# A change to a kernel

A Trainium2 kernel in raw Bass. Each change is traced through the code before it is run; then its result is given, and at the end why.

## The inputs

From the reference program:

~~~python
kernel_name = 'mk_prb_d1_jaxref_r4_a749c7'
~~~

The reference program's inputs, by name, type and shape:

~~~text
L0_attn_x: float32 [8, 512, 256]
L0_attn_Wq: float32 [256, 1024]
L0_attn_Wk: float32 [256, 1024]
L0_attn_Wv: float32 [256, 1024]
L0_attn_proj: float32 [64, 64]
L0_attn_Wo: float32 [1024, 256]
L0_attn_bo: float32 [256]
L0_ffn_g1: float32 [256]
L0_ffn_g2: float32 [256]
L0_ffn_wq: float32 [256, 256]
L0_ffn_wk: float32 [256, 64]
L0_ffn_wv: float32 [256, 64]
L0_ffn_wo: float32 [256, 256]
L0_ffn_gate: float32 [256, 4]
L0_ffn_w1: float32 [4, 256, 768]
L0_ffn_w2: float32 [4, 768, 256]
L0_ffn_w3: float32 [4, 256, 768]
~~~

## The kernel

This version passes the check below. Parts that the changes do not touch are left out, as marked.

~~~python
from contextlib import ExitStack
import concourse.bass as bass
from concourse import mybir
F32 = mybir.dt.float32
F32R = mybir.dt.float32r
BF16 = mybir.dt.bfloat16
ALU = mybir.AluOpType
ACT = mybir.ActivationFunctionType
AX = mybir.AxisListType.X
P = 128
B, S, D = 8, 512, 256
NJ = S // P
KT = D // P
LN_EPS = 1e-5
RMS_EPS = 1.1920928955078125e-07
LIN_EPS = 1e-6
NH, NKV, HD = 16, 4, 16
NU = NH // 2
NQ = NH // 4
PARTS_Q = ((0, 0), (16, 1), (48, 0))
PARTS_K = ((0, 0), (16, 0), (48, 1))
SHIFT_ROW = 32
P_OFF = (0, 512, 1024, 896)
# ... lines 24 to 29 stand in the diff
    def __init__(self, sem, per):
        self.sem, self.per, self.b, self.k = sem, per, 0, 0
    def start(self, b):
        self.b, self.k = b, 0
    def link(self, eng, ins):
        self.k += 1
        assert self.k <= self.per, "more steps than counted"
        ins.then_inc(self.sem, 1)
        eng.wait_ge(self.sem, self.b * self.per + self.k)
    def end(self):
        assert self.k == self.per, (self.k, self.per)
def first(b):
    return isinstance(b, int) and b == 0
def mm3(nc, out, lh, ll, rh, rl, start, stop):
    nc.tensor.matmul(out, lh, rh, start=start, stop=False)
    nc.tensor.matmul(out, lh, rl, start=False, stop=False)
    return nc.tensor.matmul(out, ll, rh, start=False, stop=stop)
def softmax_attention(nc, x, g1, wq, wk, wv, wo, ident_d, mask_d, cos_d, sin_d, qk_d, y2_d):
# ... lines 48 to 50 left out
    with ExitStack() as ctx:
        def sb(name, shape, dt=F32):
            return ctx.enter_context(nc.sbuf_tensor(name, shape, dt))
        def sem(name):
            return ctx.enter_context(nc.semaphore(name))
        ident = sb("ident", [P, P])
# ... lines 57 to 62 left out
        WQ, WK, WV = 2 * D, 4 * 64, NKV * HD
        wA = [sb(f"wA{i}", [P, KT, WQ + WK + WV], F32R) for i in range(2)]
# ... lines 65 to 81 left out
        qs = [sb(f"qs{i}", [P, NU, S], F32R) for i in range(2)]
# ... lines 83 to 93 left out
        ps = ctx.enter_context(nc.psum_tensor("ps", [P, 8, 512], F32))
        FRONT, MAXB, EXPB, PVB, TAILB = 0, 1, 4, 6, 7
        consts_loaded = sem("consts_loaded")
        weights_loaded = sem("weights_loaded")
        pool_prep = Steps(sem("pool_prep_step"), 1)
        dve_prep = Steps(sem("dve_prep_step"), 3)
        weights_ready = sem("weights_ready")
        zeros_ready = sem("zeros_ready")
# ... lines 102 to 106 left out
        ln_steps = Steps(sem("ln_step"), 6)
# ... lines 108 to 111 left out
        parts_steps = Steps(sem("parts_step"), 6)
# ... lines 113 to 183 left out
        def load_stacks(sp, f, e, par, half):
# ... lines 185 to 188 left out
            elif first(f):
                sp.wait_ge(zeros_ready, 1)
            if half == 0:
                sp.wait_ge(parts_stored, 16 * 3 * (f + 1))
            sp.dma_start(q[SHIFT_ROW:SHIFT_ROW + 65:64, us, :],
                         zrow[:].broadcast_to([2, NU // 2, S])).then_inc(stacked[half], 16)
# ... lines 195 to 201 left out
        def pe_part(pe, f, m, e, t, par):
            for what, n, k in order(f, m, e, t):
                if what == "front":
                    bank = ps[:, FRONT, :]
# ... lines 206 to 251 left out
                elif what == "exp":
# ... lines 253 to 257 left out
                    at = 0
# ... lines 259 to 266 left out
                elif what == "pv":
# ... lines 268 to 272 left out
                    for i in range(NJ):
                        w = S - i * P
                        for s in range(4):
                            last = nc.tensor.matmul(ps[32 * s:32 * s + 32, PVB, i * P:], v32[1 - par][:, i, n, :],
                                                    prob[:, n % 2, s, P_OFF[i]:P_OFF[i] + w],
                                                    start=(i == 0), stop=(i == NJ - 1),
                                                    tile_position=(0, 32 * s))
# ... lines 280 to 305 left out
        def act_part(act, f, m, e, t, par):
            for what, n, k in order(f, m, e, t):
                if what == "front" and n < KT:
                    act.wait_ge(front_psum, NF * f + n + 1)
                    nc.scalar.copy(xrT[0][:, n, :], ps[:, FRONT, :]).then_inc(front_hi, 1)
# ... lines 311 to 324 left out
                elif what == "pv":
# ... lines 326 to 328 left out
                    nc.scalar.copy(oT[:, n % 2, :], ps[:, PVB, :]).then_inc(pv_evac, 1)
                elif what == "tail" and n < KT:
                    act.wait_ge(tail_psum, NT * t + n + 1)
                    nc.scalar.copy(o2T[0][:, n, :], ps[:, TAILB, :]).then_inc(tail_hi, 1)
        def dve_part(dve, f, m, e, t, par):
# ... lines 334 to 338 left out
            for what, n, k in order(f, m, e, t):
                bank = ps[:, FRONT, :]
                if what == "stats":
# ... lines 342 to 354 left out
                    nc.vector.tensor_scalar(vin[:, 1, :], vt[:], RMS_EPS, None, ALU.add).then_inc(stats_ready, 1)
                elif what == "rows":
# ... lines 357 to 359 left out
                    for j in range(NJ):
                        nc.vector.tensor_scalar(xr[:, j, :], x_sb[:, j, :], mv[:, j, 0:1], sc[:, j:j + 1],
                                                ALU.subtract, ALU.mult).then_inc(xr_ready, 1)
                elif what == "front":
                    if n < KT:
                        dve.wait_ge(front_hi, KT * f + n + 1)
                        nc.vector.tensor_tensor(xrT[1][:, n, :], bank, xrT[0][:, n, :].bitcast(F32),
                                                ALU.subtract).then_inc(front_evac, 1)
                    elif n < 8:
# ... lines 369 to 372 left out
                        nc.vector.tensor_tensor((rs if rot else rc)[:, T, :], bank, (sin if rot else cos)[:],
                                                ALU.mult).then_inc(front_evac, 1)
# ... lines 375 to 394 left out
                elif what == "ot":
                    dve.wait_ge(ot_psum, NQ * e + n + 1)
                    o = ps[:, TAILB, :].rearrange("p (j s c) -> p j s c", j=NJ, s=4)
                    nc.vector.reciprocal(rsum[:], o[:, :, :, HD]).then_inc(ot_recip, 1)
                    dve.wait_ge(ot_recip, NQ * e + n + 1)
                    nc.vector.tensor_tensor(on2[:, :, n * 64:(n + 1) * 64].rearrange("p j (s c) -> p j s c", s=4),
                                            o[:, :, :, 0:HD], rsum[:].unsqueeze(3).broadcast_to([P, NJ, 4, HD]),
                                            ALU.mult).then_inc(ot_evac, 1)
                elif what == "tail":
                    if n < KT:
                        dve.wait_ge(tail_hi, KT * t + n + 1)
                        nc.vector.tensor_tensor(o2T[1][:, n, :], ps[:, TAILB, :], o2T[0][:, n, :].bitcast(F32),
                                                ALU.subtract).then_inc(tail_evac, 1)
# ... lines 408 to 414 left out
        def pool_part(pool, f, m, e, t, par):
            if f is None:
                return
            if not first(f):
# ... lines 419 to 424 left out
            for T in range(3):
                pool.wait_ge(front_evac, NF * f + 2 * T + 4)
                if T == 0 and not first(f):
                    pool.wait_ge(parts_stored, 16 * 3 * f)
                parts_steps.link(pool, nc.gpsimd.tensor_tensor(qk[:, 0, T, :], rc[:, T, :], rs[:, T, :], ALU.add))
                parts_steps.link(pool, nc.gpsimd.tensor_tensor(rc[:, T, :], rc[:, T, :], rs[:, T, :], ALU.add))
                nc.gpsimd.tensor_tensor(qk[:, 1, T, :], rc[:, T, :], qk[:, 0, T, :].bitcast(F32),
                                        ALU.subtract).then_inc(parts_ready, 1)
            parts_steps.end()
# ... lines 434 to 447 left out
        def _(sp):
            sp.dma_start(ident[:], ident_d).then_inc(consts_loaded, 16)
            sp.dma_start(mask, mask_d).then_inc(consts_loaded, 16)
            sp.dma_start(cos[:], cos_d).then_inc(consts_loaded, 16)
            sp.dma_start(sin[:], sin_d).then_inc(consts_loaded, 16)
            sp.dma_start(g1c[:], g1.rearrange("(k p) -> p k", p=P), allow_slow_non_contiguous=True).then_inc(consts_loaded, 16)
            sp.dma_start(raw[:, :, 0:D], wq.rearrange("(k p) n -> p k n", p=P)).then_inc(weights_loaded, 16)
            sp.dma_start(raw[:, :, D:D + WV], wk.rearrange("(k p) n -> p k n", p=P)).then_inc(weights_loaded, 16)
            sp.dma_start(raw[:, :, D + WV:D + 2 * WV], wv.rearrange("(k p) n -> p k n", p=P)).then_inc(weights_loaded, 16)
# ... lines 457 to 460 left out
        def _(pe):
            pe.wait_ge(consts_loaded, 16 * 5)
            nc.tensor.transpose(ps[:, TAILB, 0:P], mask, ident[:]).then_inc(mask_turned, 1)
            pe.wait_ge(weights_ready, 2)
            pe.wait_ge(zeros_ready, 1)
# ... lines 466 to 470 left out
        def _(pool):
            nc.gpsimd.memset(mhalf[:], -0.5)
            for i in range(2):
                nc.gpsimd.memset(v32[i][:], 0.0)
                nc.gpsimd.memset(qs[i][:].bitcast(F32), 0.0)
                nc.gpsimd.memset(kp[i][:].bitcast(F32), 0.0)
            nc.gpsimd.memset(negm[:], 0.0)
            pool_prep.link(pool, nc.gpsimd.memset(zrow[:], 0.0))
            for i in range(2):
                last = nc.gpsimd.memset(v32[i][:, :, :, HD:HD + 1], 1.0)
            last.then_inc(zeros_ready, 1)
            program(pool, pool_part)
        @block.vector
        def _(dve):
            dve.wait_ge(consts_loaded, 16 * 5)
            nc.vector.tensor_copy(identb[:], ident[:])
# ... lines 487 to 490 left out
            for kt in range(KT):
                ins = nc.vector.tensor_scalar(raw[:, kt, 0:D + 2 * WV], raw[:, kt, 0:D + 2 * WV],
                                              g1c[:, kt:kt + 1], None, ALU.mult)
            dve_prep.link(dve, ins)
# ... lines 495 to 498 left out
            for kt in range(KT):
                qv = raw[:, kt, 0:D].rearrange("p (h c) -> p h c", c=HD)
                kv = raw[:, kt, D:D + WV].rearrange("p (h c) -> p h c", c=HD)
                nc.vector.tensor_copy(hi[:, kt, 0:D], raw[:, kt, 0:D])
                nc.vector.tensor_copy(hi[:, kt, WQ + WK:], raw[:, kt, D + WV:D + 2 * WV])
                for src, at, n in ((qv, D, D), (kv, WQ + P, WV), (kv, WQ + P + WV, WV)):
                    dst = hi[:, kt, at:at + n].rearrange("p (h c) -> p h c", c=HD)
                    nc.vector.tensor_scalar(dst[:, :, 0:8], src[:, :, 8:16], -1.0, None, ALU.mult)
                    nc.vector.tensor_copy(dst[:, :, 8:16], src[:, :, 0:8])
                for at in (WQ, WQ + WV):
                    nc.vector.tensor_copy(hi[:, kt, at:at + WV], raw[:, kt, D:D + WV])
            dve_prep.link(dve, nc.vector.tensor_copy(wO[0][:], on2[:, 0:KT, :]))
            for kt in range(KT):
                h32 = hi[:, kt, :].bitcast(F32)
                qv = raw[:, kt, 0:D].rearrange("p (h c) -> p h c", c=HD)
                kv = raw[:, kt, D:D + WV].rearrange("p (h c) -> p h c", c=HD)
                for src, at, n in ((raw[:, kt, 0:D], 0, D), (raw[:, kt, D:D + WV], WQ, WV),
                                   (raw[:, kt, D:D + WV], WQ + WV, WV), (raw[:, kt, D + WV:D + 2 * WV], WQ + WK, WV)):
                    nc.vector.tensor_tensor(lo[:, kt, at:at + n], src, h32[:, at:at + n], ALU.subtract)
                for src, at, n in ((qv, D, D), (kv, WQ + P, WV), (kv, WQ + P + WV, WV)):
                    dst = lo[:, kt, at:at + n].rearrange("p (h c) -> p h c", c=HD)
                    h = h32[:, at:at + n].rearrange("p (h c) -> p h c", c=HD)
                    nc.vector.scalar_tensor_tensor(out=dst[:, :, 0:8], in0=src[:, :, 8:16], scalar=-1.0, in1=h[:, :, 0:8],
                                                   op0=ALU.mult, op1=ALU.subtract)
                    nc.vector.tensor_tensor(dst[:, :, 8:16], src[:, :, 0:8], h[:, :, 8:16], ALU.subtract)
            dve_prep.link(dve, nc.vector.tensor_tensor(wO[1][:], on2[:, 0:KT, :], wO[0][:].bitcast(F32), ALU.subtract))
            dve.wait_ge(zeros_ready, 1)
# ... lines 526 to 531 left out
def linear_attention(nc, x, wq, wk, wv, proj, wo, bo, ident_d, sel_d, y2_d, z_d, r1_d):
# ... lines 533 to 535 left out
    with ExitStack() as ctx:
        def sb(name, shape, dt=F32):
            return ctx.enter_context(nc.sbuf_tensor(name, shape, dt))
        def sem(name):
            return ctx.enter_context(nc.semaphore(name))
        ident = sb("ident2", [P, P])
# ... lines 542 to 544 left out
        WQ, WK, WV = ([sb(f"{n}{i}", [P, KT, INNER], F32R) for i in range(2)] for n in ("WQ", "WK", "WV"))
# ... lines 546 to 550 left out
        vin = sb("vin2", [P, NJ])
        inv = sb("inv2", [P, NJ])
        xb = sb("xb", [P, NJ, D])
# ... lines 554 to 576 stand in the diff
        turned = sem("w_turned")
        turned_copied = sem("w_turned_copied")
        folded = sem("w_folded")
        hi_made = sem("w_hi_made")
        lo_made = sem("w_lo_made")
# ... lines 582 to 587 stand in the diff
        stats_ready = sem("stats2_ready")
        roots_ready = sem("roots2_ready")
        ln_steps = Steps(sem("ln2_step"), 2)
# ... lines 591 to 593 left out
        xb_ready = sem("xb_ready")
        ring_psum = sem("ring_psum")
        t_hi = sem("t_hi")
# ... lines 597 to 610 stand in the diff
        qs_hi = sem("qs_hi")
        qs_lo = sem("qs_lo")
        kw_psum = sem("kw_psum")
        kw_hi = sem("kw_hi")
        kw_lo = sem("kw_lo")
        y_psum = sem("y_psum")
        y_evac = sem("y_evac")
# ... lines 618 to 625 stand in the diff
            if u < 0:
                eng.wait_ge(ring_evac_dve, NRD * base + KT + u + 1)
            elif u < 16 and u % 4 >= 2:
                eng.wait_ge(ring_evac_act, NRA * base + 2 * (u // 4) + u % 4 - 1)
            elif u < 16:
# ... lines 631 to 633 left out
        def pe_turn(pe, n):
            for kt in range(KT):
                if not first(n):
# ... lines 637 to 639 left out
                for j in range(NJ):
                    last = nc.tensor.transpose(ps[:, RING + kt, j * P:(j + 1) * P], xn[:, j, kt * P:(kt + 1) * P], ident[:])
                last.then_inc(ring_psum, 1)
        def pe_out(pe, e, j):
            if j == 0:
                pe.wait_ge(qs_lo, NP_ * (e + 1))
                pe.wait_ge(kw_lo, NKW * (e + 1))
            elif j == 2:
                pe.wait_ge(y_evac, 2 * e + 1)
            for p in range(NP_):
                l = [QS[i][:, p, j * P:(j + 1) * P] for i in range(2)]
# ... lines 651 to 661 stand in the diff
            if p < 2:
                pe.wait_ge(kw_lo, NKW * (e + 1) - 1 + p)
            else:
                pe.wait_ge(qs_ready, NP_ * e + p - 1)
            nc.tensor.matmul(ps[:, DB + p % 2, :], SEL[:, p, :], rdT[:], start=True, stop=True).then_inc(spread_psum, 1)
        def pe_part(pe, b, n):
            pe.wait_ge(ring_evac_dve, NRD * b + KT)
            for u in range(16):
                j, w, half = u // 4, (WK, WK, WV, WV)[u % 4], u % 2
                ring_free(pe, b, u)
                for kt in range(KT):
                    l = [xnT[i][:, kt, j * P:(j + 1) * P] for i in range(2)]
                    r = [w[i][:, kt, half * 512:(half + 1) * 512] for i in range(2)]
                    last = mm3(nc, ps[:, RING + u % 2, :], *l, *r, kt == 0, kt == KT - 1)
# ... lines 676 to 686 stand in the diff
                ring_free(pe, b, 16 + p)
                for kt in range(KT):
                    l = [WQ[i][:, kt, p * P:(p + 1) * P] for i in range(2)]
                    last = mm3(nc, ps[:, RING + p % 2, :], *l, xnT[0][:, kt, :], xnT[1][:, kt, :], kt == 0, kt == KT - 1)
                last.then_inc(ring_psum, 1)
            def kw(i):
                if i == 0:
                    pe.wait_ge(kv_lo, 2 * (b + 1))
                if i >= 2:
                    pe.wait_ge(kw_lo, NKW * b + i - 1)
                elif not first(b):
                    pe.wait_ge(qs_ready, NP_ * b - 1 + i)
                for a in range(2):
                    p = 2 * i + a
                    last = mm3(nc, ps[:, DB + i % 2, a * D:(a + 1) * D], KV[0][:, p, :], KV[1][:, p, :],
                               WO[0][:, p, :], WO[1][:, p, :], True, True)
                last.then_inc(kw_psum, 1)
# ... lines 704 to 737 stand in the diff
                pe_out(pe, e, j)
        def act_turn(act, n):
# ... lines 740 to 755 stand in the diff
                    if not first(b):
# ... lines 757 to 780 stand in the diff
            for j in range(NJ):
                last = nc.vector.bn_stats(st[:, j, :], xn[:, j, :])
            ln_steps.link(dve, last)
# ... lines 784 to 786 left out
            ln_steps.link(dve, last)
            nc.vector.tensor_scalar(vin[:], mv[:, :, 1:2].rearrange("p j o -> p (j o)"), LN_EPS, None,
                                    ALU.add).then_inc(stats_ready, 1)
            ln_steps.end()
        def dve_xn(dve, n):
            dve.wait_ge(roots_ready, n + 1)
            for j in range(NJ):
                nc.vector.tensor_scalar(xn[:, j, :], xn[:, j, :], mv[:, j, 0:1], inv[:, j:j + 1],
                                        ALU.subtract, ALU.mult).then_inc(xn_ready, 1)
        def dve_r1(dve, n):
            dve.wait_ge(xn_ready, NJ * (n + 1))
            dve.wait_ge(y2_loaded, 16 * (n + 1))
            nc.vector.tensor_tensor(r1[:], r1[:], xn[:], ALU.add).then_inc(r1_ready, 1)
        def dve_turn(dve, n):
            for kt in range(KT):
                dve.wait_ge(t_hi, KT * n + kt + 1)
                nc.vector.tensor_tensor(xnT[1][:, kt, :], ps[:, RING + kt, :], xnT[0][:, kt, :].bitcast(F32),
                                        ALU.subtract).then_inc(ring_evac_dve, 1)
        def dve_z(dve, e, i):
            dve.wait_ge(y_psum, NJ * e + 2 * i + 2)
            dve.wait_ge(xb_ready, e + 1)
            nc.vector.tensor_tensor(xb[:, 2 * i:2 * i + 2, :], ps[:, YB, :].rearrange("p (j d) -> p j d", j=2),
                                    xb[:, 2 * i:2 * i + 2, :], ALU.add).then_inc(y_evac, 1)
        def dve_scale(dve, e, p):
            dve.wait_ge(spread_psum, NP_ * e + p + 1)
# ... lines 812 to 818 stand in the diff
            for j in range(NJ):
                for h in range(2):
                    dve.wait_ge(ring_psum, NR * b + KT + 4 * j + h + 1)
                    nc.vector.tensor_scalar(kf[:, j, h * 512:(h + 1) * 512], ps[:, RING + h, :], 0.0, LIN_EPS,
                                            ALU.max, ALU.add).then_inc(ring_evac_dve, 1)
# ... lines 824 to 834 stand in the diff
                    dve.wait_ge(den_psum, b)
                dve.wait_ge(ring_psum, NR * b + KT + 16 + p + 1)
                nc.vector.tensor_scalar(qf[:, p, :], ps[:, RING + p % 2, :], 0.0, LIN_EPS,
                                        ALU.max, ALU.add).then_inc(ring_evac_dve, 1)
            def kw(i):
                dve.wait_ge(kw_hi, NKW * b + i + 1)
                nc.vector.tensor_tensor(KW[1][:, 2 * i:2 * i + 2, :], ps[:, DB + i % 2, :].rearrange("p (a d) -> p a d", a=2),
# ... lines 842 to 871 stand in the diff
                dve_z(dve, e, i)
        def pool_norm(pool, n):
            pool.wait_ge(stats_ready, n + 1)
            nc.gpsimd.tensor_tensor(inv[:], vin[:], mhalf[:], ALU.pow).then_inc(roots_ready, 1)
        def pool_bias(pool, b):
            pool.wait_ge(xb_loaded, 16 * (b + 1))
            nc.gpsimd.tensor_tensor(xb[:], xb[:], bob[:].unsqueeze(1).broadcast_to([P, NJ, D]),
                                    ALU.add).then_inc(xb_ready, 1)
        def pool_load(pool, n):
            if not first(n):
# ... lines 882 to 884 left out
        def pool_part(pool, b, n):
            if n is not None:
                pool_load(pool, n)
            if not first(b):
# ... lines 889 to 892 left out
        def pool_low(pool, e):
            for p in range(NP_):
                pool.wait_ge(qs_hi, NP_ * e + p + 1)
                nc.gpsimd.tensor_tensor(QS[1][:, p, :], qs[:, p % NQR, :], QS[0][:, p, :].bitcast(F32),
                                        ALU.subtract).then_inc(qs_lo, 1)
        def sync_load(sp, n):
            if not first(n):
                sp.wait_ge(r1_stored, 16 * n)
            sp.dma_start(r1[:], y2_v[n]).then_inc(y2_loaded, 16)
        def sync_part(sp, b, n):
# ... lines 903 to 906 left out
            if not first(b):
# ... lines 908 to 917 left out
            part(eng, B - 1, None)
        block = ctx.enter_context(nc.Block())
        @block.sync
# ... lines 921 to 933 stand in the diff
            sync_load(sp, 0)
            program(sp, sync_part)
# ... lines 936 to 939 left out
        def _(pe):
            pe.wait_ge(consts_loaded, 16 * 5)
            for i in range(2):
                pe.wait_ge(w_loaded, 16 * 4)
                for p in range(NP_):
                    for kt in range(KT):
                        c = p * D + kt * P
                        last = nc.tensor.transpose(ps[:, c // 512, c % 512:c % 512 + P],
                                                   kf[:, 2 * i + kt, p * P:(p + 1) * P], ident[:])
# ... lines 949 to 952 left out
                for kt in range(KT):
                    for p in range(NP_):
                        c = p * P
                        last = nc.tensor.matmul(ps[:, 4 + 2 * kt + c // 512, c % 512:c % 512 + P],
                                                qf[:, p // 2, (p % 2) * D + kt * P:(p % 2) * D + (kt + 1) * P], pblk[:],
# ... lines 958 to 964 stand in the diff
            pe_finish(pe, B - 1)
# ... lines 966 to 972 stand in the diff
                act.wait_ge(turned, i + 1)
                if i:
                    act.wait_ge(folded, 1)
                nc.scalar.copy(qf[:, 0:4, :], ps[:, 0:4, :]).then_inc(turned_copied, 1)
                act.wait_ge(folded, i + 1)
                for kt in range(KT):
                    nc.scalar.copy(w[0][:, kt, :].rearrange("p (b n) -> p b n", b=2),
# ... lines 980 to 986 stand in the diff
        @block.gpsimd
        def _(pool):
            nc.gpsimd.memset(pblk[:], 0.0).then_inc(pblk_zero, 1)
            nc.gpsimd.memset(mhalf[:], -0.5).then_inc(mhalf_ready, 1)
            pool.wait_ge(mhalf_ready, 1)
# ... lines 992 to 999 stand in the diff
            program(pool, pool_part)
# ... lines 1001 to 1018 stand in the diff
                    last = nc.vector.tensor_tensor(w[1][:, kt, :].rearrange("p (b n) -> p b n", b=2),
                                                   ps[:, 4 + 2 * kt:6 + 2 * kt, :],
                                                   w[0][:, kt, :].rearrange("p (b n) -> p b n", b=2).bitcast(F32),
                                                   ALU.subtract)
# ... lines 1023 to 1029 left out
def experts(nc, g2, gate, w1, w2, w3, ident_d, z_d, r1_d, out):
# ... lines 1031 to 1033 left out
    with ExitStack() as ctx:
        def sb(name, shape, dt=F32):
            return ctx.enter_context(nc.sbuf_tensor(name, shape, dt))
        def sem(name):
            return ctx.enter_context(nc.semaphore(name))
        ident = sb("ident3", [P, P])
# ... lines 1040 to 1068 left out
        ps = ctx.enter_context(nc.psum_tensor("ps3", [P, 8, 512], F32))
        YB = 4
        consts_loaded = sem("consts3_loaded")
        w_loaded = [sem(f"w3_loaded{i}") for i in range(3)]
        hi_steps = Steps(sem("w3_hi"), 3 * NE)
        w_split = sem("w3_split")
        gate_steps0 = Steps(sem("gate_prep"), 2)
        zeros_ready = sem("zeros3_ready")
        r1_loaded = sem("r1_loaded")
        z_loaded = sem("z_loaded")
        n_steps = Steps(sem("norm3_step"), 3)
# ... lines 1080 to 1087 left out
        gate_steps = Steps(sem("gate_step"), 10)
# ... lines 1089 to 1100 left out
        def pe_turn(pe, n):
            if not first(n):
                pe.wait_ge(h_ready, NH_ * n)
            pe.wait_ge(xf_ready, NJ * (n + 1))
            for kt in range(KT):
                for j in range(NJ):
                    last = nc.tensor.transpose(ps[:, kt, j * P:(j + 1) * P], xf[:, j, kt * P:(kt + 1) * P], ident[:])
# ... lines 1108 to 1116 left out
        def pe_part(pe, b, n):
            def hidden(i):
# ... lines 1119 to 1121 left out
                elif i == 1:
# ... lines 1123 to 1125 left out
                for w, bank in ((W1, 2 * (i % 2)), (W3, 2 * (i % 2) + 1)):
                    for kt in range(KT):
                        l = [w[h][:, e, kt, m * P:(m + 1) * P] for h in range(2)]
                        last = mm3(nc, ps[:, bank, :], *l, xfT[0][:, kt, :], xfT[1][:, kt, :], kt == 0, kt == KT - 1)
                last.then_inc(ab_psum, 1)
            def down(i):
                e, m = divmod(i, NM)
                pe.wait_ge(h_lo, NH_ * b + i + 1)
                if m == 0 and not (first(b) and e == 0):
                    pe.wait_ge(y_evac, NE * b + e)
                for j in range(NJ):
                    l = [hT[h][:, i % NHR, j * P:(j + 1) * P] for h in range(2)]
                    last = mm3(nc, ps[:, YB + j, 0:D], *l, W2[0][:, e, m, :], W2[1][:, e, m, :], m == 0, m == NM - 1)
# ... lines 1139 to 1149 left out
        def act_turn(act, n):
            for kt in range(KT):
                act.wait_ge(xt_psum, KT * n + kt + 1)
                nc.scalar.copy(xfT[0][:, kt, :], ps[:, kt, :]).then_inc(xt_hi, 1)
# ... lines 1154 to 1156 left out
        def act_part(act, b, n):
            for i in range(NH_ + 1):
# ... lines 1159 to 1165 left out
                if i:
# ... lines 1167 to 1172 left out
                    nc.scalar.copy(hT[0][:, k % NHR, :], h32[:, k % 2, :]).then_inc(h_hi, 1)
# ... lines 1174 to 1176 left out
        def dve_norm(dve, n):
# ... lines 1178 to 1188 left out
            nc.vector.scalar_tensor_tensor(out=ms[:], in0=ms[:], scalar=RMS_EPS, in1=var,
                                           op0=ALU.add, op1=ALU.add).then_inc(ms_ready, 1)
# ... lines 1191 to 1194 left out
            for j in range(NJ):
                nc.vector.tensor_scalar(xf[:, j, :], r1[:, j, :], inv[:, j:j + 1], None, ALU.mult).then_inc(xf_ready, 1)
        def dve_turn(dve, n):
            for kt in range(KT):
                dve.wait_ge(xt_hi, KT * n + kt + 1)
                nc.vector.tensor_tensor(xfT[1][:, kt, :], ps[:, kt, :], xfT[0][:, kt, :].bitcast(F32),
                                        ALU.subtract).then_inc(xt_lo, 1)
        def dve_gate(dve, n):
# ... lines 1203 to 1209 left out
            nc.vector.tensor_tensor(lg[:], lg[:], wide(lmax[:]), ALU.subtract).then_inc(lmax_ready, 1)
# ... lines 1211 to 1228 left out
            nc.vector.tensor_tensor(comb[:], comb[:], wide(lsum[:]), ALU.mult).then_inc(comb_ready, 1)
            s.end()
        comb_ready = sem("comb_ready")
        def dve_part(dve, b, n):
            def weigh(e):
# ... lines 1234 to 1239 left out
                for j in range(NJ):
                    last = nc.vector.scalar_tensor_tensor(out=acc[:, j, :], in0=ps[:, YB + j, 0:D], scalar=comb[:, j, e:e + 1],
                                                          in1=acc[:, j, :], op0=ALU.mult, op1=ALU.add)
                last.then_inc(y_evac, 1)
            for i in range(NH_):
# ... lines 1245 to 1247 left out
                elif not first(b):
                    dve.wait_ge(h_lo, NH_ * b - 1 + i)
                nc.vector.tensor_tensor(h32[:, i % 2, :], sl[:, i % 2, :], ps[:, 2 * (i % 2) + 1, :],
                                        ALU.mult).then_inc(h_ready, 1)
# ... lines 1252 to 1263 left out
        def pool_part(pool, b, n):
            if n is not None:
                pool_load(pool, n)
            for i in range(NH_):
                pool.wait_ge(h_hi, NH_ * b + i + 1)
                nc.gpsimd.tensor_tensor(hT[1][:, i % NHR, :], h32[:, i % 2, :], hT[0][:, i % NHR, :].bitcast(F32),
                                        ALU.subtract).then_inc(h_lo, 1)
# ... lines 1271 to 1274 left out
        def pool_acc(pool, n):
            pool.wait_ge(z_loaded, 16 * (n + 1))
            pool.wait_ge(r1_loaded, 16 * (n + 1))
            nc.gpsimd.tensor_tensor(acc, acc, r1, ALU.add).then_inc(acc_ready, 1)
        def pool_load(pool, n):
            if not first(n):
# ... lines 1281 to 1299 left out
        def _(sp):
            sp.dma_start(ident[:], ident_d).then_inc(consts_loaded, 16)
            sp.dma_start(g2c[:], g2.rearrange("(k p) -> p k", p=P), allow_slow_non_contiguous=True).then_inc(consts_loaded, 16)
            sp.dma_start(graw[:], gate.rearrange("(k p) e -> p k e", p=P)).then_inc(consts_loaded, 16)
# ... lines 1304 to 1313 left out
        def _(pe):
            pe.wait_ge(consts_loaded, 16 * 3)
# ... lines 1316 to 1325 left out
        def _(pool):
            nc.gpsimd.memset(mhalf[:], -0.5).then_inc(zeros_ready, 1)
            pool.wait_ge(zeros_ready, 1)
# ... lines 1329 to 1334 left out
        def _(dve):
            nc.vector.memset(over[:], 0.0)
            dve.wait_ge(consts_loaded, 16 * 3)
            for kt in range(KT):
                last = nc.vector.tensor_scalar(G[0][:, kt, :], graw[:, kt, :], g2c[:, kt:kt + 1], None, ALU.mult)
            gate_steps0.link(dve, last)
            for kt in range(KT):
                last = nc.vector.scalar_tensor_tensor(out=G[1][:, kt, :], in0=graw[:, kt, :], scalar=g2c[:, kt:kt + 1],
                                                      in1=G[0][:, kt, :].bitcast(F32), op0=ALU.mult, op1=ALU.subtract)
            gate_steps0.link(dve, last)
            for i, (e, k) in enumerate(CH):
                dve.wait_ge(w_loaded[i % 3], 16 * (i // 3 + 1))
                if k < 2:
                    w = (W1, W3)[k]
                    src = chunk(i).rearrange("p (k n) -> p k n", n=HID)
                    for kt in range(KT):
                        last = nc.vector.tensor_scalar(w[0][:, e, kt, :], src[:, kt, :], g2c[:, kt:kt + 1], None, ALU.mult)
                    hi_steps.link(dve, last)
                    for kt in range(KT):
                        last = nc.vector.scalar_tensor_tensor(out=w[1][:, e, kt, :], in0=src[:, kt, :],
                                                              scalar=g2c[:, kt:kt + 1], in1=w[0][:, e, kt, :].bitcast(F32),
                                                              op0=ALU.mult, op1=ALU.subtract)
                else:
                    src = chunk(i).rearrange("p (k n) -> p k n", n=D)
                    hi_steps.link(dve, nc.vector.tensor_copy(W2[0][:, e, :, :], src))
                    last = nc.vector.tensor_tensor(W2[1][:, e, :, :], src, W2[0][:, e, :, :].bitcast(F32), ALU.subtract)
# ... lines 1361 to 1368 left out
def build(nc, t, out):
# ... lines 1370 to 1373 left out
    softmax_attention(nc, t['L0_attn_x'], t['L0_ffn_g1'], t['L0_ffn_wq'], t['L0_ffn_wk'], t['L0_ffn_wv'],
                      t['L0_ffn_wo'], t['ident'], t['mask'], t['cos'], t['sin'], qk_d, y2_d)
    linear_attention(nc, t['L0_attn_x'], t['L0_attn_Wq'], t['L0_attn_Wk'], t['L0_attn_Wv'], t['L0_attn_proj'],
                     t['L0_attn_Wo'], t['L0_attn_bo'], t['ident'], t['sel'], y2_d, z_d, r1_d)
    experts(nc, t['L0_ffn_g2'], t['L0_ffn_gate'], t['L0_ffn_w1'], t['L0_ffn_w2'], t['L0_ffn_w3'], t['ident'],
            z_d, r1_d, out)
# ... lines 1380 to 1394 stand in the diff
    }
def kernel(**inputs):
    import numpy as np
# ... lines 1398 to 1400 left out
    arrays = {f"in_{n}": np.ascontiguousarray(inputs[n]) for n in _INS}
    arrays |= {f"in_{n}": a for n, a in constants().items()}
    t = {n[3:]: nc.dram_tensor(n, a.shape, mybir.dt.from_np(a.dtype), kind="ExternalInput").ap()
# ... lines 1404 to 1408 left out
~~~

## The check

Each version is built for the chip and then run in the instruction-level simulator with its race detector on. The run must end, and the outputs must be finite and agree with the reference within bounds. A version can fail by a data race, a semaphore race, a deadlock, NaN or inf, wrong values, a read of memory that it has not written, or a refusal by the build. The simulator fills memory that was never written with NaN and refuses most reads of bytes that still belong to an earlier tile. The race detector takes semaphore waits and drains, with what follows from them, as order. Queue order serves between TensorE's matmuls and transposes, except in the row-tile case below; on another engine it does not order a compute instruction's write after an earlier compute instruction's read, whatever the distance. It also counts as data races, when nothing orders them, two engines on one PSUM bank and 32-partition quadrant, reads included; two matmuls from different row tiles of one tiling mode into one bank and quadrant; and two Pool instructions in which different Q7 cores both read or both write the same 16 partitions, the cores being counted from each operand's start partition. A wait on an engine's compute instruction covers its earlier compute instructions. Most reads of SBUF or PSUM bytes last written under another tensor's name are refused, padding included.

## Change 1, to the kernel above

~~~diff
--- before.py
+++ after.py
@@ -24,6 +24,8 @@
 LH, LD = 16, 64
 INNER = LH * LD
 NP_ = LH // 2
+PW = 2 * LD + 1
+CT = 32
 NE, HID = 4, 768
 NM = HID // P
 class Steps:
@@ -554,23 +556,24 @@
         r1 = sb("r1", [P, NJ, D])
         xnT = [sb(f"xnT{i}", [P, KT, S], F32R) for i in range(2)]
         kf = sb("kf", [P, NJ, INNER])
-        va = sb("va", [P, NJ, INNER])
-        ones = sb("ones", [P, 1])
-        hm = sb("hm", [P, 2])
+        va = sb("va", [P, NJ, NP_, PW])
+        epsb = sb("epsb", [P, 1])
+        hm = sb("hm", [P, NP_, CT])
         SEL = sb("SEL", [P, NP_, P], F32R)
+        lowm = sb("lowm", [P, 1])
         KV = [sb(f"KV{i}", [P, NP_, P], F32R) for i in range(2)]
         KW = [sb(f"KW{i}", [P, NP_, D], F32R) for i in range(2)]
-        kss = sb("kss", [P, NP_, 2])
+        kss = sb("kss", [P, NP_, CT])
         qf = sb("qf", [P, NP_, S])
-        rd = sb("rd", [P, NJ, LH])
-        rh = sb("rh", [P, NJ, LH], F32R)
-        rdz = sb("rdz", [P, NJ, P])
         rdT = sb("rdT", [P, S], F32R)
         NQR = 4
         qs = sb("qs", [P, NQR, S])
+        kvf = qs[:, 0:2, :].rearrange("p a (q c) -> p (a q) c", c=P)
+        rd, rh = qs[:, 3, :], qs[:, 2, :].bitcast(F32R)
         QS = [sb(f"QS{i}", [P, NP_, S], F32R) for i in range(2)]
         ps = ctx.enter_context(nc.psum_tensor("ps2", [P, 8, 512], F32))
-        RING, KVB, DB, SUMB, YB = 0, 2, 4, 6, 7
+        RING, KVB, DENB, DB, YB = 0, 2, 4, 5, 7
+        NUM = [(KVB + i // 3, (i % 3) * PW) for i in range(NP_)]
         consts_loaded = sem("consts2_loaded")
         w_loaded = sem("w2_loaded")
         pblk_zero = sem("pblk_zero")
@@ -582,6 +585,7 @@
         pool_lo_made = sem("w_pool_lo_made")
         zeros_ready = sem("zeros2_ready")
         mhalf_ready = sem("mhalf2_ready")
+        ones_ready = sem("ones2_ready")
         x_loaded = sem("x2_loaded")
         y2_loaded = sem("y2_loaded")
         xb_loaded = sem("xb_loaded")
@@ -597,14 +601,15 @@
         ring_evac_dve = sem("ring_evac_dve")
         ring_evac_act = sem("ring_evac_act")
         kv_psum = sem("kv_psum")
+        kv_evac = sem("kv_evac")
+        kvt_psum = sem("kvt_psum")
         kv_hi = sem("kv_hi")
         kv_lo = sem("kv_lo")
-        sums_psum = sem("sums_psum")
         kss_ready = sem("kss_ready")
         den_psum = sem("den_psum")
-        div_steps = Steps(sem("div_step"), 3)
+        den_evac = sem("den_evac")
         rd_ready = sem("rd_ready")
-        rdt_psum = sem("rdt_psum")
+        rd_hi = sem("rd_hi")
         rdt_ready = sem("rdt_ready")
         spread_psum = sem("spread_psum")
         qs_ready = sem("qs_ready")
@@ -618,8 +623,8 @@
         z_stored = sem("z_stored")
         NR = 16 + NP_ + KT
         NRD, NRA = 8 + NP_ + KT, 8
-        DEN = 64
-        OUT_AFTER = (7, 10, 13, 15)
+        SPREAD_AFTER = range(4, 4 + NP_)
+        OUT_AFTER = range(12, 12 + NJ)
         NKW = NP_ // 2
         def ring_free(eng, base, u):
             u -= 2
@@ -651,11 +656,6 @@
                 last = mm3(nc, ps[:, YB, (j % 2) * D:(j % 2 + 1) * D], *l, KW[0][:, p, :], KW[1][:, p, :],
                            p == 0, p == NP_ - 1)
             last.then_inc(y_psum, 1)
-        def pe_turn_den(pe, e):
-            pe.wait_ge(rd_ready, e + 1)
-            for j in range(NJ):
-                last = nc.tensor.transpose(ps[:, KVB, j * P:(j + 1) * P], rdz[:, j, :], ident[:])
-            last.then_inc(rdt_psum, 1)
         def pe_spread(pe, e, p):
             if p == 0:
                 pe.wait_ge(rdt_ready, e + 1)
@@ -676,11 +676,8 @@
                 last.then_inc(ring_psum, 1)
                 if first(b):
                     continue
-                if u == 0:
-                    pe_turn_den(pe, b - 1)
-                elif u <= NP_ // 2:
-                    pe_spread(pe, b - 1, 2 * u - 2)
-                    pe_spread(pe, b - 1, 2 * u - 1)
+                if u in SPREAD_AFTER:
+                    pe_spread(pe, b - 1, SPREAD_AFTER.index(u))
                 elif u in OUT_AFTER:
                     pe_out(pe, b - 1, OUT_AFTER.index(u))
             def query(p):
@@ -704,34 +701,35 @@
             query(0)
             query(1)
             pe.wait_ge(ring_evac_dve, NRD * b + KT + 8)
-            for p in range(NP_):
-                for j in range(NJ):
-                    last = nc.tensor.matmul(ps[:, SUMB, p:p + 1], kf[:, j, p * P:(p + 1) * P], ones[:],
-                                            start=(j == 0), stop=(j == NJ - 1))
-            last.then_inc(sums_psum, 1)
             pe.wait_ge(ring_evac_act, NRA * (b + 1))
             for p in range(NP_):
+                bank, at = NUM[p]
                 for j in range(NJ):
-                    last = nc.tensor.matmul(ps[:, KVB + p // 4, (p % 4) * P:(p % 4 + 1) * P], va[:, j, p * P:(p + 1) * P],
-                                            kf[:, j, p * P:(p + 1) * P], start=(j == 0), stop=(j == NJ - 1))
+                    last = nc.tensor.matmul(ps[:, bank, at:at + PW], kf[:, j, p * P:(p + 1) * P], va[:, j, p, :],
+                                            start=(j == 0), stop=(j == NJ - 1))
             last.then_inc(kv_psum, 1)
-            for p in range(2, NP_):
+            query(2)
+            query(3)
+            pe.wait_ge(kv_evac, b + 1)
+            pe.wait_ge(kss_ready, b + 1)
+            for p in range(NP_):
+                last = nc.tensor.transpose(ps[:, KVB + p // 4, (p % 4) * P:(p % 4 + 1) * P], kvf[:, p, :], ident[:])
+            last.then_inc(kvt_psum, 1)
+            for p in range(4, NP_):
                 query(p)
             if n is not None:
                 pe_turn(pe, n)
             kw(0)
-            kw(1)
-            pe.wait_ge(kss_ready, b + 1)
             pe.wait_ge(ring_evac_dve, NRD * b + KT + 8 + NP_)
-            for j in range(NJ):
-                for p in range(NP_):
-                    last = nc.tensor.matmul(ps[:, SUMB, DEN + j * LH + 2 * p:DEN + j * LH + 2 * p + 2],
-                                            qf[:, p, j * P:(j + 1) * P], kss[:, p, :], start=True, stop=True)
+            for g in range(2):
+                for c in range(4):
+                    p = 4 * g + c
+                    last = nc.tensor.matmul(ps[CT * c:CT * c + CT, DENB, :], kss[:, p, :], qf[:, p, :],
+                                            start=(g == 0), stop=(g == 1), tile_position=(0, CT * c))
             last.then_inc(den_psum, 1)
-            kw(2)
-            kw(3)
+            for i in range(1, NKW):
+                kw(i)
         def pe_finish(pe, e):
-            pe_turn_den(pe, e)
             for p in range(NP_):
                 pe_spread(pe, e, p)
             for j in range(NJ):
@@ -740,16 +738,13 @@
             for kt in range(KT):
                 act.wait_ge(ring_psum, NR * n + kt + 1)
                 nc.scalar.copy(xnT[0][:, kt, :], ps[:, RING + kt, :]).then_inc(t_hi, 1)
-        def act_turn_den(act, e):
-            act.wait_ge(rdt_psum, e + 1)
-            nc.scalar.copy(rdT[:], ps[:, KVB, :]).then_inc(rdt_ready, 1)
         def act_high(act, e, p):
             act.wait_ge(qs_ready, NP_ * e + p + 1)
             nc.scalar.copy(QS[0][:, p, :], qs[:, p % NQR, :]).then_inc(qs_hi, 1)
-        HIGH_BEFORE = ((0, 1), (2,), (3, 4, 5, 6), (7,), (), (), (), ())
+        HIGH_BEFORE = ((), (), (0, 1), (2,), (3, 4, 5), (6,), (7,), ())
         def act_part(act, b, n):
             if not first(b):
-                act_turn_den(act, b - 1)
+                act_rd(act, b - 1)
                 act.wait_ge(kv_psum, b)
             for j in range(NJ):
                 for h in range(2):
@@ -757,24 +752,37 @@
                         for p in HIGH_BEFORE[2 * j + h]:
                             act_high(act, b - 1, p)
                     act.wait_ge(ring_psum, NR * b + KT + 4 * j + 2 + h + 1)
-                    nc.scalar.copy(va[:, j, h * 512:(h + 1) * 512], ps[:, RING + h, :]).then_inc(ring_evac_act, 1)
+                    nc.scalar.copy(va[:, j, 4 * h:4 * h + 4, 0:P],
+                                   ps[:, RING + h, :].rearrange("p (q c) -> p q c", c=P)).then_inc(ring_evac_act, 1)
             act.wait_ge(kv_psum, b + 1)
+            for bank in range(3):
+                m = min(3, NP_ - 3 * bank)
+                last = nc.scalar.copy(kvf[:, 3 * bank:3 * bank + m, :],
+                                      ps[:, KVB + bank, 0:m * PW].rearrange("p (q c) -> p q c", c=PW)[:, :, 0:P])
+            last.then_inc(kv_evac, 1)
+            act.wait_ge(kvt_psum, b + 1)
             for a in range(2):
-                nc.scalar.copy(diagonal(KV[0], a), ps_diagonal(a)).then_inc(kv_hi, 1)
+                nc.scalar.copy(diagonal(KV[0], a), diagonal(kvt, a)).then_inc(kv_hi, 1)
             if n is not None:
                 act_turn(act, n)
             for i in range(NKW):
+                if i == 1:
+                    act.wait_ge(den_psum, b + 1)
+                    nc.scalar.activation(rd, ps[:, DENB, :], ACT.Identity, bias=epsb[:]).then_inc(den_evac, 1)
                 act.wait_ge(kw_psum, NKW * b + i + 1)
                 nc.scalar.copy(KW[0][:, 2 * i:2 * i + 2, :], ps[:, DB + i % 2, :].rearrange("p (a d) -> p a d", a=2)
                                ).then_inc(kw_hi, 1)
         def act_finish(act, e):
-            act_turn_den(act, e)
+            act_rd(act, e)
             for p in range(NP_):
                 act_high(act, e, p)
+        def act_rd(act, e):
+            act.wait_ge(rd_ready, e + 1)
+            nc.scalar.copy(rh, rd).then_inc(rd_hi, 1)
+        va_k = va[:, 0:2, :, :].rearrange("p j q c -> p (j q c)")[:, 0:KT * INNER].rearrange("p (k n) -> p k n", k=KT)
+        kvt = ps[:, KVB:KVB + 2, :].rearrange("p b (q c) -> p (b q) c", c=P)
         def diagonal(t, a):
             return t[64 * a:64 * a + 64, :, LD * a:LD * a + LD]
-        def ps_diagonal(a):
-            return ps[64 * a:64 * a + 64, KVB:KVB + 2, :].rearrange("p b (q c) -> p (b q) c", c=P)[:, :, LD * a:LD * a + LD]
         def dve_stats(dve, n):
             ln_steps.start(n)
             dve.wait_ge(x_loaded, 16 * (n + 1))
@@ -812,7 +820,7 @@
             if p >= NQR:
                 dve.wait_ge(qs_lo, NP_ * e + p - NQR + 1)
             nc.vector.tensor_tensor(qs[:, p % NQR, :], ps[:, DB + p % 2, :], qf[:, p, :], ALU.mult).then_inc(qs_ready, 1)
-        SCALE_AFTER = ((), (0, 1, 2, 3, 4, 5), (6, 7), (), (), (), (), ())
+        SCALE_AFTER = ((), (), (0,), (1, 2, 3), (4,), (5, 6, 7), (), ())
         def dve_part(dve, b, n):
             if not first(b):
                 dve.wait_ge(kv_psum, b)
@@ -824,11 +832,12 @@
                     if not first(b):
                         for p in SCALE_AFTER[2 * j + h]:
                             dve_scale(dve, b - 1, p)
+                    if h and j == 0 and not first(b):
+                        dve_rd(dve, b - 1)
                 if n is not None and j:
                     (dve_stats, dve_xn, dve_r1)[j - 1](dve, n)
                 if j >= 2 and not first(b):
                     dve_z(dve, b - 1, j - 2)
-            div_steps.start(b)
             def query(p):
                 if p == 0 and not first(b):
                     dve.wait_ge(qs_ready, NP_ * b)
@@ -842,30 +851,33 @@
                                         KW[0][:, 2 * i:2 * i + 2, :].bitcast(F32), ALU.subtract).then_inc(kw_lo, 1)
             query(0)
             query(1)
-            dve.wait_ge(sums_psum, b + 1)
-            nc.vector.tensor_tensor(kss[:], hm[:].unsqueeze(1).broadcast_to([P, NP_, 2]),
-                                    ps[:, SUMB, 0:NP_].unsqueeze(2).broadcast_to([P, NP_, 2]), ALU.mult).then_inc(kss_ready, 1)
+            dve.wait_ge(kv_psum, b + 1)
+            for bank in range(3):
+                m = min(3, NP_ - 3 * bank)
+                sums = ps[:, KVB + bank, 0:m * PW].rearrange("p (q c) -> p q c", c=PW)[:, :, P:P + 1]
+                last = nc.vector.tensor_tensor(kss[:, 3 * bank:3 * bank + m, :], hm[:, 3 * bank:3 * bank + m, :],
+                                               sums.broadcast_to([P, m, CT]), ALU.mult)
+            last.then_inc(kss_ready, 1)
+            query(2)
+            query(3)
             for a in range(2):
                 dve.wait_ge(kv_hi, 2 * b + a + 1)
-                nc.vector.tensor_tensor(diagonal(KV[1], a), ps_diagonal(a), diagonal(KV[0], a).bitcast(F32),
+                nc.vector.tensor_tensor(diagonal(KV[1], a), diagonal(kvt, a), diagonal(KV[0], a).bitcast(F32),
                                         ALU.subtract).then_inc(kv_lo, 1)
-            for p in range(2, NP_):
+            for p in range(4, NP_):
                 query(p)
             if n is not None:
                 dve_turn(dve, n)
-            kw(0)
-            kw(1)
-            dve.wait_ge(den_psum, b + 1)
-            div_steps.link(dve, nc.vector.tensor_scalar(rd[:], ps[:, SUMB, DEN:DEN + NJ * LH].rearrange("p (j h) -> p j h", j=NJ),
-                                                        LIN_EPS, None, ALU.add))
-            div_steps.link(dve, nc.vector.reciprocal(rd[:], rd[:]))
-            div_steps.link(dve, nc.vector.tensor_copy(rh[:], rd[:]))
-            nc.vector.tensor_copy(rdz[:, :, 0:LH], rh[:].bitcast(F32))
-            nc.vector.tensor_tensor(rdz[:, :, 64:64 + LH], rd[:], rh[:].bitcast(F32), ALU.subtract).then_inc(rd_ready, 1)
-            div_steps.end()
-            kw(2)
-            kw(3)
+            for i in range(NKW):
+                kw(i)
+        def dve_rd(dve, e):
+            dve.wait_ge(den_evac, e + 1)
+            nc.vector.reciprocal(rd, rd).then_inc(rd_ready, 1)
+            dve.wait_ge(rd_hi, e + 1)
+            nc.vector.scalar_tensor_tensor(out=rdT[:], in0=rh.bitcast(F32), scalar=lowm[:, 0:1], in1=rd,
+                                           op0=ALU.mult, op1=ALU.add).then_inc(rdt_ready, 1)
         def dve_finish(dve, e):
+            dve_rd(dve, e)
             for p in range(NP_):
                 dve_scale(dve, e, p)
             for i in range(2):
@@ -921,13 +933,13 @@
         def _(sp):
             sp.dma_start(ident[:], ident_d).then_inc(consts_loaded, 16)
             sp.dma_start(bob[:], bo.rearrange("(a d) -> a d", a=1).broadcast_to([P, D])).then_inc(consts_loaded, 16)
-            sp.dma_start(qf[:, 4:6, :].rearrange("p a n -> p (a n)"), sel_d).then_inc(consts_loaded, 16)
+            sp.dma_start(qf[:, 4:7, :].rearrange("p a n -> p (a n)")[:, 0:NP_ * P + 1], sel_d).then_inc(consts_loaded, 16)
             sp.wait_ge(pblk_zero, 1)
             for a in range(2):
                 sp.dma_start(pblk[64 * a:64 * a + 64, 64 * a:64 * a + 64], proj).then_inc(consts_loaded, 16)
             for i, w in enumerate((wq, wk)):
                 sp.dma_start(kf[:, 2 * i:2 * i + 2, :], w.rearrange("(k p) n -> p k n", p=P)).then_inc(w_loaded, 16)
-            sp.dma_start(va[:, 0:KT, :],
+            sp.dma_start(va_k,
                          wv.rearrange("(k p) n -> p k n", p=P)).then_inc(w_loaded, 16)
             sp.dma_start(qs[:].rearrange("p a n -> p (a n)").rearrange("p (k n) -> p k n", k=NP_),
                          wo.rearrange("(k p) n -> p k n", p=P)).then_inc(w_loaded, 16)
@@ -958,7 +970,8 @@
                                                 start=True, stop=True)
                 last.then_inc(folded, 1)
             pe.wait_ge(lo_made, 2)
-            pe.wait_ge(zeros_ready, 2)
+            pe.wait_ge(zeros_ready, 3)
+            pe.wait_ge(ones_ready, 1)
             pe.wait_ge(pool_lo_made, 2)
             pe_turn(pe, 0)
             program(pe, pe_part)
@@ -966,7 +979,7 @@
         @block.scalar
         def _(act):
             act.wait_ge(w_loaded, 16 * 4)
-            nc.scalar.copy(WV[0][:], va[:, 0:KT, :]).then_inc(hi_made, 1)
+            nc.scalar.copy(WV[0][:], va_k).then_inc(hi_made, 1)
             nc.scalar.copy(WO[0][:], qs[:].rearrange("p a n -> p (a n)").rearrange("p (k n) -> p k n", k=NP_)
                            ).then_inc(hi_made, 1)
             for i, w in enumerate((WQ, WK)):
@@ -980,7 +993,7 @@
                                    ps[:, 4 + 2 * kt:6 + 2 * kt, :]).then_inc(hi_made, 1)
             act.wait_ge(lo_made, 2)
             act.wait_ge(pool_lo_made, 2)
-            act.wait_ge(zeros_ready, 2)
+            act.wait_ge(zeros_ready, 3)
             act_turn(act, 0)
             program(act, act_part)
             act_finish(act, B - 1)
@@ -992,8 +1005,10 @@
             pool.wait_ge(hi_made, 2)
             nc.gpsimd.tensor_tensor(WO[1][:], qs[:].rearrange("p a n -> p (a n)").rearrange("p (k n) -> p k n", k=NP_),
                                     WO[0][:].bitcast(F32), ALU.subtract).then_inc(pool_lo_made, 1)
-            nc.gpsimd.tensor_tensor(WV[1][:], va[:, 0:KT, :], WV[0][:].bitcast(F32),
+            nc.gpsimd.tensor_tensor(WV[1][:], va_k, WV[0][:].bitcast(F32),
                                     ALU.subtract).then_inc(pool_lo_made, 1)
+            pool.wait_ge(pool_lo_made, 2)
+            nc.gpsimd.memset(va[:, :, :, P:PW].rearrange("p j q c -> p (j q) c"), 1.0).then_inc(ones_ready, 1)
             pool_load(pool, 0)
             pool_norm(pool, 0)
             pool.wait_ge(consts_loaded, 16 * 5)
@@ -1001,18 +1016,23 @@
             pool_low(pool, B - 1)
         @block.vector
         def _(dve):
-            nc.vector.memset(ones[:], 1.0)
-            nc.vector.memset(hm[:], 0.0)
-            nc.vector.memset(rdz[:], 0.0).then_inc(zeros_ready, 1)
+            nc.vector.memset(epsb[:], LIN_EPS)
+            nc.vector.memset(hm[:], 0.0).then_inc(zeros_ready, 1)
             dve.wait_ge(zeros_ready, 1)
-            for a in range(2):
-                nc.vector.memset(hm[64 * a:64 * a + 64, a:a + 1], 1.0)
             for i in range(2):
-                nc.vector.tensor_copy(KV[i][:], rdz[:, 0:1, :].broadcast_to([P, NP_, P]))
+                for c in range(0, P, CT):
+                    last = nc.vector.tensor_copy(KV[i][:, :, c:c + CT], hm[:])
+            last.then_inc(zeros_ready, 1)
+            dve.wait_ge(zeros_ready, 2)
+            for g in range(2):
+                for a in range(2):
+                    r = 2 * g + a
+                    nc.vector.memset(hm[64 * a:64 * a + 64, 4 * g:4 * g + 4, r:r + CT // 2 + 1:CT // 2], 1.0)
             dve.wait_ge(consts_loaded, 16 * 5)
+            nc.vector.tensor_copy(lowm[:], qf[:, 6, 0:1])
             nc.vector.tensor_copy(SEL[:].rearrange("p q c -> p (q c)"), qf[:, 4:6, :].rearrange("p a n -> p (a n)")
                                   ).then_inc(zeros_ready, 1)
-            dve.wait_ge(zeros_ready, 2)
+            dve.wait_ge(zeros_ready, 3)
             for i, w in enumerate((WQ, WK)):
                 for kt in range(KT):
                     dve.wait_ge(hi_made, 2 + 2 * i + kt + 1)
@@ -1380,15 +1400,18 @@
 def constants():
     import numpy as np
     q, k = np.arange(P)[:, None], np.arange(P)[None, :]
-    sel = np.zeros((P, NP_, P), dtype=np.float32)
-    for h in range(LH):
-        sel[[h, LD + h], h // 2, h % 2 * LD:h % 2 * LD + LD] = 1.0
+    sel = np.zeros((P, NP_ * P + 1), dtype=np.float32)
+    for p in range(NP_):
+        for a in range(2):
+            r, c = CT * (p % 4) + 2 * (p // 4) + a, p * P + a * LD
+            sel[[r, r + CT // 2], c:c + LD] = 1.0
+    sel[np.arange(P) % CT >= CT // 2, NP_ * P] = -1.0
     inv_freq = (np.float32(1.0) / np.float32(10000.0) ** (np.arange(0, HD, 2, dtype=np.float32) / np.float32(HD)))
     angle = (np.arange(S, dtype=np.float32)[:, None] * inv_freq.astype(np.float32)[None, :]).astype(np.float32)
     angle = np.tile(np.concatenate([angle, angle], axis=-1).T, (P // HD, 1))
     return {
         'ident': np.eye(P, dtype=np.float32),
-        'sel': sel.reshape(P, NP_ * P),
+        'sel': sel,
         'mask': np.where(k > q, np.float32(-1e30), np.float32(0.0)).astype(np.float32),
         'cos': np.ascontiguousarray(np.cos(angle), dtype=np.float32),
         'sin': np.ascontiguousarray(np.sin(angle), dtype=np.float32),
~~~

### Trace

1. Hunks in order.
   - Constants: PW = 129, CT = 32.
   - Buffers: `va` becomes [P, 4, 8, 129]; `ones`, `rd`, `rh` and `rdz` go as tensors; `epsb` and `lowm` are new; `hm` and `kss` become [P, 8, 32]. `kvf`, `rh` and `rd` become views of `qs` slots 0-1, 2 and 3.
   - PSUM: RING 0-1, KVB 2-3, DENB 4, DB 5-6, YB 7. NUM maps pairs to banks 2, 3 and 4 (3, 3 and 2 pairs).
   - Semaphores: `ones_ready`, `kv_evac`, `kvt_psum`, `den_evac` and `rd_hi` added; `sums_psum`, `rdt_psum` and `div_step` removed.
   - PE: denominator transpose dropped, spread moved to u = 4..11, out to u = 12..15, kv matmul operands swapped, kv transposes and column-tiled denominator matmuls added.
   - ACT: `act_rd`, `kvf` evacuation, rd activation. DVE: `dve_rd`, kss per bank, SCALE_AFTER moved.
   - Setup: sel has 1025 columns, `va_k` replaces `va[:, 0:KT, :]`, memsets change, `zeros_ready` reaches 3.

2. Space per partition: `va` grows 16384 to 16512 B; `hm` 8 to 1024; `kss` 64 to 1024; `lowm` adds 4. `rd` and `rh` save 512, `rdz` 2048. The sum is about -450 B, so nothing grows.

3. PSUM shapes. Three pairs take 387 fp32 of 512, inside a bank. All 24 column ranges are disjoint. Each pair's group runs start to stop before the next start, so `first_mm` clearing the bank's bits costs finished groups nothing.

4. kv operands. `kf` as lhsT gives out[k-feature, v-feature], with column 128 as the k sum from the ones column. Both operands are plain F32, as before. `kvf` holds K^T V; the transposes restore V^T K, the old orientation. Only the diagonal blocks are copied to KV, with zeros elsewhere. Numerically consistent.

5. Do `kvf` writes collide with live `qs` slots? In body b, `kvf` uses slots 0-1 once ACT passes `kv_psum >= b+1`. Old readers are ACT's `act_high` and Pool's `pool_low` for b-1. ACT's copies are its own queue's earlier reads, and both they and Pool's reads need order. PE reaches the kv matmul after `pe_out(b-1, 0)` at u = 12, whose wait `qs_lo >= NP_*(e+1)` covers all Pool reads of b-1. ACT's `act_high` increments `qs_hi`, on which Pool waits, so the same chain orders it. DVE's `dve_scale` writes precede through `qs_ready`. Closed by `pe.wait_ge(qs_lo, NP_ * (e + 1))`. For b = 0, the setup readers of `qs` are WO[0] (ACT) and WO[1] (Pool); PE waits `pool_lo_made` 2 first.

6. `rd` (slot 3) is written by ACT after `den_psum`, later than `kv_psum`; the same chain covers it. `act_rd` writes `rh` in slot 2 in the next body after `rd_ready`. All slots are then read or rewritten by `dve_scale(b-1, p)`: p = 0 writes slot 0, where `kvf` was last read by PE transposes. The scale waits for `spread_psum`, a PE increment later than those transposes. p = 2 and 3 overwrite `rh` and `rd`, which DVE's own `scalar_tensor_tensor` read. A write after a read on DVE is not ordered by queue, but spread waits `rdt_ready`, which that read instruction increments, and `dve_scale` waits `spread_psum`. ACT's read of `rd` incremented `rd_hi`, which DVE waited on. Closed.

7. `dve_rd` itself: it waits `den_evac`, then runs reciprocal in place, then waits `rd_hi`, which ACT raises after `rd_ready`. Read-after-write is ordered. `rdT` is F32R [P, 512]: hi rows use lowm 0 and give 0*rh + rd; lower rows give rd - rh. Hi rows are rd, rounded on writing to F32R, and low rows are the residual, provided rounding agrees with ACT's. `rdT` overwrites the previous body's: PE spreads of b-2 finished, followed by DVE's `spread_psum` waits. Closed.

8. Rows of DENB. Group c occupies rows 32c..32c+31; kss for p = 4g+c has ones in columns r = 2g+a and r+16. Slice r:r+17:16 yields r and r+16. Row 32c+2g+a holds the denominator of head 2p+a; g = 0 and g = 1 add, with zeros in each other's columns. `sel` matches r = 32(p%4)+2(p//4)+a and r+16. Unused rows hold 0, plus eps 1e-5 or 1e-6: LIN_EPS = 1e-6, reciprocal 1e6, finite, and SEL zeroes them. `lowm` is -1 where row%32 >= 16. Good.

9. Accumulation across c: order is g = 0, c = 0..3, then g = 1. Each c is its own quadrant, so `first_mm` clears only its own. Column tiles at different quadrants with row 0; full K of 128. The attention's pv matmuls use the same form with `tile_position=(0, 32 * s)`. Different column tiles may share a bank. `kss` and `qf` are F32 and readable.

10. DENB bank 4 also receives NUM pairs 6-7. Is bank 4 read by ACT (`kvf`) and DVE (`kss`) at the same time? Both wait only on `kv_psum >= b+1`. ACT copies banks 2, 3 and 4 into `kvf`; DVE reads sums from 2, 3 and 4 into `kss`. What orders them? ACT: `act.wait_ge(kv_psum, b + 1)`, then three copies, `kv_evac`. DVE: query(0), query(1), `dve.wait_ge(kv_psum, b + 1)`, then three `tensor_tensor` reads. No printed line waits on `kv_evac` on DVE, and none on `kss_ready` on ACT. PE waits on both, but afterwards.

11. Does any indirect order exist? DVE's next wait between is none: query(1) precedes, and it waits on `ring_psum`, not on ACT. ACT reaches its copies right after the kv wait, having ended its `va` copies, which PE needed. DVE's query(0) and query(1) need `ring_psum` from PE, which issues them before the kv matmuls; `pe.wait_ge(ring_evac_dve, NRD * b + KT + 8)` requires only the eight kf evacuations. So both engines are released by the same increment, reading bank 2, all four quadrants. ACT starts at bank 2 and DVE starts at bank 2. The Trainium skill's PSUM page says ScalarE-read with VectorE-read in one bank and quadrant collides, even at disjoint columns. The check counts reads too.

12. Could the old code have the same pattern? There the sums lay in SUMB 6 while ACT read KVB 2-3, so DVE's kss read shared no bank with ACT; and `diagonal` reads on DVE waited `kv_hi`. The change moved the sums into the banks that ACT evacuates. In the new `diagonal(kvt, a)` pair, ACT a = 1 uses partitions 64-127 while DVE a = 0 uses 0-63: different quadrants, clean.

13. Remaining places. DB moved to 5-6 and spread writes DB; kw writes DB after `qs_ready` waits. kw(0) before den uses bank 5, clear of DENB. The next body's kv write to bank 4 follows ACT's rd read via `den_evac`, `rd_ready`, `rdt_ready`. `hm` zero writes precede KV copies by `zeros_ready`; the later `hm` ones memset waits `zeros_ready` 2. The ones memset on `va` waits `pool_lo_made` 2; ACT's `va_k` read precedes through `hi_made`. The `va_k` region is 2048 of 2064 floats, in bounds. No deadlock is seen: u = 4 spread needs `dve_rd` after kf j = 0, within reach.

14. Weighing: the certain-by-structure fault is the unordered ACT and DVE reads of PSUM banks 2, 3 and 4 in the very first body, b = 0. No earlier build refusal appears in the printed lines. The forecast is a PSUM bank conflict reported as a data race between `nc.scalar.copy(kvf[...])` and the kss `tensor_tensor`.

Verdict before the run: it fails with a data race (chance of passing: 6 in 100).

### Result

The version failed with a data race.

~~~text
PsumBankConflict: PSUM bank conflict (core 0): Activation READ(ps2) and the earlier DVE READ(ps2) both use PSUM bank 2, partitions 0-31, and nothing orders them: the earlier instruction is DVE instruction #826 and engine Activation is only synchronized with DVE instructions through #822.
Prior Instruction I-8577 : DVE TensorTensor wait:S[kv_psum]>=1 out=[dt.float32@kss_set:[[256, 128], [1, 96]]] in=[dt.float32@hm_set:[[256, 128], [1, 96]], dt.float32@ps2_set+1152:[[4096, 128], [129, 3], [0, 32]]] op=AluOpType.mult 
Current Instruction I-8152 : ACT TensorCopy wait:S[kv_psum]>=1 out=[dt.float32@qs_set:[[2048, 128], [1, 384]]] in=[dt.float32@ps2_set+1024:[[4096, 128], [129, 3], [1, 128]]] 
~~~

## Trying a fix

Steps 10 and 11 found this. Activation I-8152 is the first `kvf` copy; the earlier DVE #826, I-8577, is the first `kss` product. Both wait only `S[kv_psum]>=1` and read bank 2. ACT must also wait for `kss_ready`, raised after all three DVE reads.

~~~diff
--- before.py
+++ after.py
@@ -756,4 +756,5 @@
                                    ps[:, RING + h, :].rearrange("p (q c) -> p q c", c=P)).then_inc(ring_evac_act, 1)
             act.wait_ge(kv_psum, b + 1)
+            act.wait_ge(kss_ready, b + 1)
             for bank in range(3):
                 m = min(3, NP_ - 3 * bank)
~~~

The wait puts ACT's reads of banks 2, 3 and 4 after DVE's. `kss_ready` rises once per body, so `b + 1` is the right count. No cycle forms: before the `kss` products DVE needs only `query(0)`, `query(1)` and `kv_psum`, which PE supplies without `kv_evac`. PE already waits for both before the transposes. The remaining risk is a second fault in the moved spread schedule or the `qs` views; the printed orders show none. Chance of passing: 85 in 100.

The patched version passed the check.

The run confirms that one wait on ACT closes the race; the patched version was not run on a chip. It cures the fault and keeps the change, giving up the overlap of ACT's `kvf` copies with DVE's `kss` products. The opposite order, ACT first, would serve too. "DVE needs only" is too narrow: `dve_rd` also waits for `den_evac` and `rd_hi`. ACT raises both before these copies, so no cycle follows.

## Why change 1 failed

The rule that decides the case stands in the check and on the PSUM page of the Trainium skill: two engines must be ordered per bank and quadrant, reads against reads included. Before the change `SUMB` was bank 6, so DVE read the sums there while ACT read the `KVB` banks.

A chip could return wrong data where the two reads overlap in time: the PSUM page measures ScalarE-read against VectorE-read raising `PSUM_COLLISION` with wrong data.

The trace in hindsight. Two details of the trace need correction, and neither touches the verdict. Step 3 counts 24 column ranges, but `NUM` has 8, one for each pair, and they are disjoint. Step 8 says that `kss` has ones in columns r and r+16, but the ones are in `hm`; `kss` holds the key sums there. Steps 10 and 11 decided it and hold, and step 12 correctly found what had kept the engines apart.

The space sum of step 2 recounts to -452 B, agreeing with its "about -450 B".

The patched version differs from the failing one in one wait, so its pass settles in the simulator the doubts closed in steps 5 to 9 and 13: the `kvf`, `rd` and `rh` views of `qs`, the rounding of `rdT` left conditional in step 7, the column-tiled denominators and the deadlock question. No second fault showed.

To carry over. When results are packed into PSUM banks that another engine also evacuates, check that the two readers are ordered with each other wherever they share a bank and quadrant: a shared wait on the producing matmul orders neither reader before the other, and even reads of disjoint columns in one bank and quadrant collide when they overlap in time.
